# A change to a kernel

A Trainium2 kernel in raw Bass. Each change is traced through the code before it is run; then its result is given, and at the end why.

## The inputs

The reference program's inputs, by name, type and shape:

~~~text
L0_attn_a_hidden_states: float32 [8, 1024, 128]
L0_attn_a_conv_w: float32 [128, 4]
L0_attn_a_Wq: float32 [128, 64]
L0_attn_a_Wk: float32 [128, 64]
L0_attn_a_Wv: float32 [128, 128]
L0_attn_a_Wb: float32 [128, 4]
L0_attn_a_Wg: float32 [128, 128]
L0_attn_a_norm_w: float32 [32]
L0_attn_a_Wo: float32 [128, 128]
L0_attn_b_W_rkv: float32 [128, 384]
L0_attn_b_b_rkv: float32 [384]
L0_attn_b_W_o: float32 [128, 128]
L0_attn_b_b_o: float32 [128]
L0_attn_b_nu_log: float32 [128]
L0_attn_b_gamma_log: float32 [128]
L0_ffn_router_w: float32 [8, 128]
L0_ffn_w_fc: float32 [8, 128, 512]
L0_ffn_b_fc: float32 [8, 512]
L0_ffn_w_proj: float32 [8, 512, 128]
L0_ffn_b_proj: float32 [8, 128]
~~~

## The kernel

This version passes the check below. Parts that the changes do not touch are left out, as marked.

~~~python
from contextlib import ExitStack
import concourse.bass as bass
from concourse import mybir
F32 = mybir.dt.float32
F32R = mybir.dt.float32r
U32 = mybir.dt.uint32
ALU = mybir.AluOpType
ACT = mybir.ActivationFunctionType
AXX = mybir.AxisListType.X
P = 128
D = 128
HEADS = 4
# ... lines 13 to 16 left out
C = 32
Q = P // C
SUB = 16
# ... lines 20 to 23 left out
def bc(ap, axis, n):
    v = ap.unsqueeze(axis)
    shape = list(v.shape)
    shape[axis] = n
    return v.to_broadcast(shape)
class Chain:
    def __init__(self, eng, sem):
        self.eng, self.sem, self.base, self.k = eng, sem, 0, 0
    def mark(self, ins):
        ins.then_inc(self.sem, 1)
        self.k += 1
        return self.k
    def link(self, ins):
        self.mark(ins)
        self.wait()
    def wait(self, k=None):
        self.eng.wait_ge(self.sem, self.base + (self.k if k is None else k))
    def enter(self, i, per):
        self.done, self.per, self.k = self.base + self.k, per, 0
        self.base = i * per + self.done
    def leave(self, n):
        assert self.k == self.per, f"{self.k} links in the body, {self.per} stated"
        self.base, self.k = self.done + n * self.per, 0
def hybrid_kernel(nc, ap, out, phases=4):
    assert phases == 4
    B, L, _ = ap["hidden"].shape
    NB = B * L // P
    BPB = L // P
    E, _, HID = ap["w_fc"].shape
    HC = HID // P
    GB = 4
    GT = GB * P
    NT = (2 * B * L - E) // GT + E
    CAP = B * L + GT
    SPARE = E * CAP
    ROW = D + 2 * E
    TO = D + E
# ... lines 61 to 64 left out
    GPB = BPB // GB
    assert GPB == 2 and B == 2 * Q and L == B * P
    CG = BPB // 2
# ... lines 68 to 72 left out
    with ctx:
        delta_ctx = ExitStack()
        def sb(name, shape, dt=F32):
            return ctx.enter_context(nc.sbuf_tensor(name, [P] + shape, dt))
        def sb1(name, shape, dt=F32):
            return delta_ctx.enter_context(nc.sbuf_tensor(name, [P] + shape, dt))
        def sem(name):
            return ctx.enter_context(nc.semaphore(name))
        ps = ctx.enter_context(nc.psum_tensor("ps", [P, 8, 512], F32))
        x = sb("x", [NB, D])
        ident = sb("ident", [P])
# ... lines 84 to 86 left out
        neg_half = sb("neg_half", [NB])
        e_col = sb("e_col", [1])
        iota8 = sb("iota8", [E])
        ids = sb("ids", [NB])
        first = sb("first", [E])
        restart = sb("restart", [E, BPB])
# ... lines 93 to 95 left out
        ones_row = sb("ones_row", [P])
# ... lines 97 to 107 left out
        router = sb("router", [P])
        routerT = sb("routerT", [E])
# ... lines 110 to 117 stand in the diff
        mv = sb("mv", [BPB, 2])
        unused = sb("unused", [1])
# ... lines 120 to 125 stand in the diff
        kqv = sb1("kqv", [BPB, G0])
        gs = sb1("gs", [4, BPB, HEADS * DV])
        th = sb1("th", [BPB, HEADS])
        beta = sb1("beta", [BPB, HEADS])
# ... lines 130 to 136 left out
        kT = sb1("kT", [CG, P])
        qT = sb1("qT", [3, CG, P])
        kqm = sb1("kqm", [CG, 2, 2, P])
        gp = sb1("gp", [3, BPB, HEADS, C])
# ... lines 141 to 148 stand in the diff
        wT = sb1("wT", [2, CG, P])
        vp = sb1("vp", [2, 2, HEADS * DV])
        S = sb1("S", [2, Q, 2 * DV])
        oq = sb1("oq", [2, 2, HEADS * DV])
# ... lines 153 to 156 left out
        def flat(v):
            return v.rearrange("p s t -> p (s t)")
        def diagonal_blocks(t, i, what):
            start, dims = {
                "ml": (0, [[C, i], [1, i]]),
                "row": (C * i, [[1, i]]),
                "row out": (i, [[C, i]]),
            }[what]
# ... lines 165 to 188 stand in the diff
        t_end = sb("t_end", [E])
        t_at = sb("t_at", [E])
# ... lines 191 to 222 left out
        xs = nc.dram_tensor("xs", [SPARE + GT, ROW], F32, kind="Internal").ap()
        res = [nc.dram_tensor(f"res{m}", [2 * B * L, D], F32, kind="Internal").ap() for m in range(2)]
        SEMS = {}
        def s(name):
            if name not in SEMS:
                SEMS[name] = sem(name)
            return SEMS[name]
        block = ctx.enter_context(nc.Block())
        x_g = x[:, :, :].rearrange("p (g c r) d -> p g c r d", c=CG, r=2)
        L_VAR, L_RSTD, L_Y, L_T, L_CONV = 1, 2, 4, 9, 32
        A_PROJ, A_NORM, A_KN, A_R, A_KQT, A_GRAM = 0, 8, 20, 22, 26, 33
# ... lines 234 to 242 stand in the diff
        N_W = 17
        N_PREP = 2 * E
# ... lines 245 to 254 left out
        def _(sp):
# ... lines 256 to 278 left out
            for k in range(N_PREP):
                e, kind = divmod(k, 2)
                sp.wait_ge(s("p_lo"), k + 1)
                sp.dma_start(wblob[e, :, kind * 2 * HID:(kind + 1) * 2 * HID],
                             hl[:, :, :].rearrange("p z f -> p (z f)").bitcast(F32)).then_inc(s("p_out"), 16)
# ... lines 284 to 286 left out
            with nc.allow_non_contiguous_dma(reason="64 bytes a partition and expert, once"):
                sp.dma_start(wblob.rearrange("e p w -> p e w")[:, :, 4 * HID:WB], cst[:, :, :]).then_inc(s("p_cst"), 16)
            sp.wait_ge(s("fillers"), 1)
            sp.dma_start(xs[SPARE:SPARE + GT, :].rearrange("(p j) c -> p j c", j=GB), filler[:, :, :]).then_inc(s("spare"), 16)
            def moe_sync(m):
                def sm(name):
                    return s(f"moe_{name}")
# ... lines 294 to 299 left out
                for p in range(2):
                    sp.wait_ge(sm(f"sent{p}"), 16 * 2 * BPB * (B // 2) * (m + 1))
                if m == 0:
                    sp.wait_ge(s("p_out"), 16 * N_PREP)
# ... lines 304 to 341 left out
        def _(pool):
# ... lines 343 to 350 left out
            pool.affine_select(out=ident[:, :], in_=ident[:, :], compare_op=ALU.not_equal, fill=1.0,
                               base=0, pattern=[[-1, P]], channel_multiplier=1)
            t_diag = t_p[:, :, :]
            pool.affine_select(out=t_diag, in_=t_diag, compare_op=ALU.not_equal, fill=1.0,
                               base=0, pattern=[[1, C], [-1, C]], channel_multiplier=0)
# ... lines 356 to 368 left out
            pool.affine_select(out=before[:, :], in_=before[:, :], compare_op=ALU.is_ge, fill=0.0,
                               base=-1, pattern=[[1, P]], channel_multiplier=-1)
# ... lines 371 to 373 left out
            ch.link(pool.affine_select(out=cst[:, :, E:2 * E], in_=cst[:, :, E:2 * E], compare_op=ALU.not_equal, fill=1.0,
                                       base=0, pattern=[[1, E], [-1, E]], channel_multiplier=0))
            ch.eng.sem_inc(s("fillers"), 1)
            for q in range(Q):
                r = slice(C * q, C * q + C)
                ins = pool.affine_select(out=m_p[r, :], in_=m_p[r, :], compare_op=ALU.is_ge, fill=0.0,
                                         base=0, pattern=[[1, C]], channel_multiplier=-1)
            ch.link(ins)
            ch.eng.sem_inc(s("consts"), 1)
            def stage_l(g, t):
                if t == L_RSTD:
                    pool.wait_ge(s("d_var"), g + 1)
                    pool.tensor_tensor(rstd[:, :], rstd[:, :], neg_half[:, 0:BPB], ALU.pow).then_inc(s("d_rstd"), 1)
            def stage_a(g, t):
                if t == A_NORM + 5:
                    pool.wait_ge(s("d_ss"), g + 1)
                    pool.tensor_tensor(rn[:, :, :], ss[:, :, :],
                                       neg_half[:, 0:2 * HEADS * BPB].rearrange("p (n h) -> p n h", n=BPB),
                                       ALU.pow).then_inc(s("d_rn"), 1)
            def post(g, half, t):
                k = t - POST[half]
                if k == 0:
                    gs4 = gs[:, g % 4, half * GB:(half + 1) * GB, :].rearrange("p n (h d) -> p (n h) d", d=DV)
                    pool.wait_ge(s("d_kqv"), (g + 1) * BPB)
                    pool.tensor_tensor(gs4, gs4, bc(normw[:, :], 1, GB * HEADS), ALU.mult).then_inc(s("d_gw"), 1)
                if k == 2:
# ... lines 400 to 405 stand in the diff
            ch.link(pool.tensor_scalar(lam[:, 2:3], lam[:, 2:3], -1.0, None, ALU.mult))
            ch.link(pool.tensor_tensor(lam[:, 1:2], e_col[:, :], lam[:, 1:2], ALU.pow))
            pool.tensor_scalar(lam[:, 1:2], lam[:, 1:2], -1.0, None, ALU.add)
            pool.tensor_tensor(lam[:, 0:1], e_col[:, :], lam[:, 2:3], ALU.pow)
            pool.tensor_scalar(half_br[:, :], b_rkv[:, 0:1], 0.5, None, ALU.mult).then_inc(s("lam_ready"), 1)
            for i in range(-3, B + 1):
# ... lines 412 to 417 stand in the diff
                        stage_a(i + 2, t)
                    if 0 <= i + 3 < B:
                        stage_l(i + 3, t)
# ... lines 421 to 439 stand in the diff
                for t in range(m * NT, (m + 1) * NT):
                    pool.wait_ge(sm("row"), t + 1)
                    for j in range(GB):
# ... lines 443 to 449 stand in the diff
            with pool.Fori(0, B) as b:
                pool.wait_ge(s("l_var"), b + 1)
                pool.tensor_tensor(rstd[:, :], rstd[:, :], neg_half[:, 0:BPB], ALU.pow).then_inc(s("l_rstd"), 1)
            route_pool(1)
            moe_pool(1)
        @block.vector
        def _(ve):
# ... lines 457 to 463 stand in the diff
                carry_wait()
                for j in range(nb):
                    ins = ve.bn_aggr(mv[:, j, :], stats[:, j, :])
                ch.link(ins)
                ve.tensor_scalar(rstd[:, 0:nb], mv[:, 0:nb, 1], LN_EPS, None, ALU.add).then_inc(s(var_sem), 1)
            def normalise(n0, nb, rstd_sem, rstd_at, y_sem):
                ve.wait_ge(s(rstd_sem), rstd_at)
                for j in range(nb):
                    ve.tensor_scalar(y[:, j, :], x[:, bass.ds(n0 + j, 1), :].rearrange("p a c -> p (a c)"),
                                     mv[:, j, 0:1], rstd[:, j:j + 1], ALU.subtract, ALU.mult).then_inc(s(y_sem), 1)
            marks = {}
            def stage_l(g, t):
# ... lines 476 to 481 left out
                if 0 <= r < 2:
# ... lines 483 to 489 left out
                    else:
                        ch.wait(marks["conv"])
# ... lines 492 to 496 left out
            def stage_a(g, t):
# ... lines 498 to 503 left out
                if t == A_NORM + 4:
                    ch.wait(marks["ss"])
                    ve.tensor_scalar(ss[:, :, :], ss[:, :, :], NORM_MIN_SQ, None, ALU.max).then_inc(s("d_ss"), 1)
                for k, (dst, c0, h0) in enumerate(((kn[:, g % 3], 0, 0), (qn[:, :, :], KW, HEADS))):
                    if t == A_KN + k:
                        ve.wait_ge(s("d_rn"), g + 1)
                        ve.tensor_tensor(dst.rearrange("p n (h d) -> p n h d", d=DK),
                                         kqv[:, :, c0:c0 + KW].rearrange("p n (h d) -> p n h d", d=DK),
                                         bc(rn[:, :, h0:h0 + HEADS], 3, DK), ALU.mult).then_inc(s("d_kn"), 1)
# ... lines 513 to 515 left out
                for half in range(GPB):
                    hb = slice(half * GB, (half + 1) * GB)
                    if t == A_R + 1 + half:
                        ch.wait(marks["beta"])
# ... lines 520 to 524 left out
                if t == A_R + 3:
                    ve.wait_ge(s("d_kn"), 2 * g + 1)
                    ve.tensor_tensor(R[:, g % 2, :, :, DV:RH], kn[:, g % 3].rearrange("p n (h d) -> p n h d", d=DK),
                                     bc(beta[:, :, :], 3, DK), ALU.mult).then_inc(s("d_R"), 1)
                c, odd = divmod(t - A_GRAM, 2)
                if 0 <= c < CG and not odd:
# ... lines 531 to 535 left out
                    ve.tensor_tensor(gp[:, g % 3, both].rearrange("p n (a h) t -> p (n a) h t", h=2), grams[:, :, :, 1],
                                     bc(bc(m_p[:, :], 1, 2), 1, 4), ALU.mult).then_inc(s("d_gp"), 1)
            def row_of_inverse(g, t, step):
# ... lines 539 to 542 left out
                if 1 <= i < C and step == 0:
                    if i == 1:
                        ve.wait_ge(s("d_np"), g + 1)
                    else:
                        ch.wait(marks["row"])
# ... lines 548 to 554 left out
                if 1 <= i < C and step == 1:
                    ch.wait(marks["prod"])
# ... lines 557 to 561 left out
            def stage_b(g, t):
                if t == B_TC:
                    ch.wait(marks["row"])
# ... lines 565 to 568 left out
            def stage_c(g, t):
                c, k = divmod(t, C_STEP)
                if c < CG:
                    at = g * CG + c
# ... lines 573 to 575 left out
                    if k == 1:
                        ve.wait_ge(s("d_ws"), at + 1)
                        ve.wait_ge(s("d_uw"), at + 1)
                        ve.tensor_tensor(by_pair(vp[:, at % 2]), by_pair(u[:, g % 2, both]), ps[:, 0:4, WS0:WS0 + 2 * DV],
                                         ALU.subtract).then_inc(s("d_vp"), 1)
                    if k == 3 and at + 1 < NCK:
                        ve.wait_ge(s("d_kv"), at + 1)
# ... lines 583 to 587 left out
                    if k == 5:
                        ve.wait_ge(s("d_pv"), at + 1)
                        ve.wait_ge(s("d_oq"), at + 1)
# ... lines 591 to 593 left out
            def post(g, half, t):
# ... lines 595 to 607 left out
                if k == 5:
                    ch.wait(marks["gs"])
                    ve.wait_ge(s("d_ro"), g * GPB + half + 1)
                    ve.tensor_tensor(o4.rearrange("p n (h d) -> p (n h) d", d=DV),
                                     gs4.rearrange("p n (h d) -> p (n h) d", d=DV),
                                     bc(ro[:, half], 2, DV), ALU.mult).then_inc(s("d_og"), 1)
                if k == 8:
                    ve.wait_ge(s("d_out"), g * GPB + half + 1)
# ... lines 616 to 621 stand in the diff
                    k += (i + 2) * E
                    ve.wait_ge(s("p_hi"), k + 1)
                    ve.tensor_tensor(hl[:, 1, :], raw[:, k % 2, :], hl[:, 0, :].bitcast(F32), ALU.subtract)\
# ... lines 625 to 627 left out
            for h in range(2):
                ch.link(ve.tensor_reduce(mcol[:, h, :], by_head[:, h], AXX, ALU.add))
                ve.tensor_reduce(head_of[:, h, 0:1], mcol[:, h, :], AXX, ALU.add).then_inc(s("masks"), 1)
            ve.memset(S[:, 0], 0.0).then_inc(s("d_S"), 1)
            for i in range(-3, B + 1):
                for t in range(SLOTS):
# ... lines 634 to 638 left out
                        stage_c(i, t)
                    if inverse:
# ... lines 641 to 646 stand in the diff
                        stage_b(i + 1, t)
                    if 0 <= i + 2 < B:
                        stage_a(i + 2, t)
                    if 0 <= i + 3 < B:
                        stage_l(i + 3, t)
# ... lines 652 to 708 stand in the diff
                    ch.link(ve.tensor_tensor(n_e[:, :], last, first[:, :], ALU.subtract))
                    ch.link(ve.tensor_tensor(over[:, :, :], bc(steps[:, :], 1, E), bc(n_e[:, :], 2, B * L // GT), ALU.is_lt))
                    ch.link(ve.tensor_reduce(t_e[:, :], over[:, :, :], AXX, ALU.add))
                    ch.link(ve.tensor_tensor_scan(t_end[:, :], ones_row[:, 0:E], t_e[:, :], 0.0, ALU.mult, ALU.add))
# ... lines 713 to 719 left out
                    ch.link(ve.tensor_scalar(row0[:, :], row0[:, :], float(-SPARE), None, ALU.add))
                    ch.link(ve.scalar_tensor_tensor(in_f[:, :, :], bc(tiles[:, :], 2, E), float(GT), bc(row0[:, :], 1, NT + 1),
                                                    ALU.mult, ALU.add))
                    ch.link(ve.tensor_tensor(in_f[:, :, :], in_f[:, :, :], in_e[:, :, :], ALU.mult))
# ... lines 724 to 737 stand in the diff
                    return s(f"moe_{name}")
                def tokens_low(t):
# ... lines 740 to 763 left out
                def rows(t):
# ... lines 765 to 767 left out
                    ve.tensor_tensor(orow[:, t % 2], ps[:, 6, :].rearrange("p (j c) -> p j c", j=GB),
                                     bc(wts[:, t % IR, :, 0], 2, D), ALU.mult).then_inc(sm("row"), 1)
# ... lines 770 to 781 left out
            ve.wait_ge(s("d_x"), GPB * B)
# ... lines 783 to 791 left out
            def linrec_vector():
# ... lines 793 to 798 left out
                def batch(b, p, first=False, last=False):
# ... lines 800 to 814 left out
                    ch.wait()
# ... lines 816 to 853 left out
        def _(act):
# ... lines 855 to 866 left out
            def stage_l(g, t):
                for r in range(2):
# ... lines 869 to 879 left out
                    if t == L_CONV + 4 * r + 4:
                        act.wait_ge(s("d_conv"), g * GPB + r + 1)
                        act.wait_ge(s("d_proj"), g * BPB)
                        act.activation(hS[:, :, r].rearrange("p c j t -> p j c t"),
                                       hT[:, r].rearrange("p j (c t) -> p j c t", t=C), ACT.Silu).then_inc(s("d_h"), 1)
# ... lines 885 to 928 left out
            def turned_w(g, c):
                act.wait_ge(s("d_wT"), g * CG + c + 1)
                act.copy(wT[:, g % 2, c, :], ps[:, BK_O, 0:P]).then_inc(s("d_wTs"), 1)
            def stage_c(g, t):
                c, k = divmod(t, C_STEP)
                if c < CG and k == 1:
                    at = g * CG + c
                    act.wait_ge(s("d_vp"), at + 1)
                    if at >= 2:
                        act.wait_ge(s("d_o"), at - 1)
# ... lines 939 to 946 left out
            def post(g, half, t):
# ... lines 948 to 951 left out
                    act.activation(osq[:, :, :], o[:, g % 2, half * GB:(half + 1) * GB, :], ACT.Square).then_inc(s("d_osq"), 1)
# ... lines 953 to 958 stand in the diff
                    k += (i + 2) * E
                    act.wait_ge(s(f"p_in{k % 2}"), 16 * (k // 2 + 1))
                    if k >= 1:
                        act.wait_ge(s("p_out"), 16 * k)
                    act.copy(hl[:, 0, :], raw[:, k % 2, :]).then_inc(s("p_hi"), 1)
            for i in range(-3, B + 1):
                for t in range(SLOTS):
                    prep_high(i, t)
                    if 0 <= i < B:
# ... lines 968 to 973 stand in the diff
                    if 0 <= i + 1 < B:
# ... lines 975 to 979 left out
                    if i == -3 and t == L_T + GPB:
                        act.wait_ge(s("setup_T"), 1)
                        act.copy(routerT[:, :], ps[:, 0, 0:E])
                        act.wait_ge(s("fillers"), 1)
# ... lines 984 to 997 stand in the diff
                def tokens_high(t):
# ... lines 999 to 1001 left out
                    act.copy(yTh[:, t % 2, :], ps[:, 4, :]).then_inc(sm("yh"), 1)
# ... lines 1003 to 1021 left out
                for t in range(t0, t1 + 1):
                    if t + 1 < t1:
                        tokens_high(t + 1)
                    for c in range(HC):
                        if t < t1:
# ... lines 1027 to 1033 stand in the diff
                    for half in range(GPB):
                        act.wait_ge(s("l_T"), b * GPB + half + 1)
                        act.copy(l_yT[:, half * GT:(half + 1) * GT].rearrange("p (j c t) -> p c j t", j=Q, t=C),
                                 ps[:, half, :].rearrange("p (c j t) -> p c j t", c=CG, t=C)).then_inc(s("l_yT"), 1)
# ... lines 1038 to 1048 left out
                    act.activation(l_r[p], l_r[p], ACT.Identity, bias=l_const[:, 1:2], scale=0.5).then_inc(s("l_r"), 1)
                    act.wait_ge(s("l_den"), b + 1)
                    act.activation(flat(l_u2), flat(l_u2), ACT.Identity, bias=l_const[:, 0:1]).then_inc(s("l_eps"), 1)
# ... lines 1052 to 1060 left out
        def _(pe):
# ... lines 1062 to 1107 left out
            def apply(g, late, t):
                for k in range(2):
                    c = 2 * late + k
                    at = g * CG + c
                    if t == UW[late][k]:
                        pe.wait_ge(s("d_R"), g + 1)
                        pe.wait_ge(s("d_inv"), g + 1)
                        pe.wait_ge(s("d_uw"), at)
# ... lines 1116 to 1124 left out
                    if t == UW[late][k] + 2:
                        pe.wait_ge(s("d_uw"), at + 1)
                        pe.wait_ge(s("d_wTs"), at)
# ... lines 1128 to 1130 left out
            def stage_c(g, t):
# ... lines 1132 to 1134 left out
                at = g * CG + c
                if k == 0:
                    pe.wait_ge(s("d_S"), at + 1)
                    pe.wait_ge(s("d_wTs"), at + 1)
                    pe.wait_ge(s("d_oq"), at)
# ... lines 1140 to 1146 left out
                if k == 2:
                    pe.wait_ge(s("d_vp"), at + 1)
                    pe.wait_ge(s("d_oq"), at + 1)
# ... lines 1150 to 1158 left out
                    pe.wait_ge(s("d_o"), at)
                    pe.wait_ge(s("d_wTs"), g * CG + min(c + 2, CG))
                    for n in range(2):
                        for h in range(HEADS):
                            k0 = n * P + h * DV
                            for j in range(Q):
                                ins = pe.matmul(ps[rows_of(j), BK_O, k0:k0 + DV], gp[rows_of(j), g % 3, 2 * c + n, h, :],
                                                vp[rows_of(j), at % 2, n, h * DV:h * DV + DV], start=True, stop=True,
                                                skip_group_check=True)
                    ins.then_inc(s("d_pv"), 1)
# ... lines 1169 to 1174 stand in the diff
                        ins = pe.transpose(ps[:, BK_P, j * P:(j + 1) * P], o[:, g % 2, half * GB + j, :], ident[:, :])
                    ins.then_inc(s("d_oT"), 1)
                if k == 7:
                    pe.wait_ge(s("d_oTs"), g * GPB + half + 1)
                    for j in range(GB):
# ... lines 1180 to 1191 stand in the diff
                    if 0 <= i + 1 < B:
                        apply(i + 1, 0, t)
# ... lines 1194 to 1197 left out
                    if i == -3 and t == L_T + GPB:
                        pe.wait_ge(s("w_in"), 16 * N_W)
                        pe.transpose(ps[:, 0, 0:E], router[0:E, :], ident[0:E, 0:E])
                        pe.transpose(ps[:, 0, 128:128 + E * HC], bfc_rows[0:E * HC, :], ident[0:E * HC, 0:E * HC])
                        pe.transpose(ps[:, 0, 256:256 + E], bpr_rows[0:E, :], ident[0:E, 0:E])\
# ... lines 1203 to 1233 stand in the diff
                def turn(t):
                    pe.wait_ge(sm(f"x{t % XB}"), 16 * (t // XB + 1))
# ... lines 1236 to 1273 left out
                for t in range(t0, t1 + 2):
# ... lines 1275 to 1277 left out
                        up(t)
                    if t >= t0 + 2:
# ... lines 1280 to 1286 stand in the diff
                    for half in range(GPB):
                        if not (type(b) is int and b < 2):
# ... lines 1289 to 1345 left out
~~~

## The check

Each version is built for the chip and then run in the instruction-level simulator with its race detector on. The run must end, and the outputs must be finite and agree with the reference within bounds. A version can fail by a data race, a semaphore race, a deadlock, NaN or inf, wrong values, a read of memory that it has not written, or a refusal by the build. The simulator fills memory that was never written with NaN and refuses most reads of bytes that still belong to an earlier tile.

## Change 1, to the kernel above

~~~diff
--- before.py
+++ after.py
@@ -110,8 +110,6 @@
         bfc_rows = sb("bfc_rows", [P])
         bpr_rows = sb("bpr_rows", [P])
         cst = sb("cst", [E, 2 * E])
-        raw = sb("raw", [2, HID])
-        hl = sb("hl", [2, HID], F32R)
         before = sb("before", [P])
         half_br = sb("half_br", [1])
         stats = sb("stats", [BPB, 6])
@@ -120,6 +118,31 @@
         pool_unused = sb("pool_unused", [4])
         rstd = sb("rstd", [BPB])
         y = sb("y", [BPB, D])
+        r_stats = sb("r_stats", [BPB, 6])
+        r_mv = sb("r_mv", [BPB, 2])
+        r_rstd = sb("r_rstd", [BPB])
+        prep_ctx = ExitStack()
+        raw = prep_ctx.enter_context(nc.sbuf_tensor("raw", [P, 2, HID], F32))
+        hl = prep_ctx.enter_context(nc.sbuf_tensor("hl", [P, 2, HID], F32R))
+        prep_ctx.close()
+        yTf = sb("yTf", [L])
+        lg = sb("lg", [BPB, E])
+        top = sb("top", [BPB, 8])
+        idx = sb("idx", [BPB, 8], U32)
+        idxf = sb("idxf", [BPB, 2])
+        dlt = sb("dlt", [BPB])
+        tnh = sb("tnh", [BPB])
+        w12 = sb("w12", [2, BPB])
+        oh = sb("oh", [2, BPB, E])
+        ohw = sb("ohw", [2, BPB, E])
+        hit = sb("hit", [BPB, E])
+        tot = sb("tot", [E, BPB])
+        run = sb("run", [2, E, BPB])
+        pos = sb("pos", [E, BPB])
+        at = sb("at", [2, BPB, E])
+        slot = sb("slot", [2, BPB])
+        slot_u = sb("slot_u", [2, 2, BPB], U32)
+        ysc = sb("ysc", [2, BPB, ROW])
         yT = sb1("yT", [2, 2, Q, 3 + P])
         hT = sb1("hT", [2, Q, P])
         hS = sb1("hS", [CG, 2, Q, C])
@@ -141,8 +164,9 @@
         n_c = sb1("n_c", [BPB, HEADS, C])
         n_p = sb1("n_p", [C, C])
         t_p = sb1("t_p", [C, C])
-        prod = sb1("prod", [2, SUB, SUB])
-        prod2 = sb1("prod2", [SUB, C])
+        prod_all = sb1("prod", [2 * SUB * SUB])
+        prod = prod_all[:, :].rearrange("p (b m l) -> p b m l", b=2, m=SUB)
+        prod2 = prod_all[:, :].rearrange("p (m l) -> p m l", m=SUB)
         t_c = sb1("t_c", [BPB, HEADS, C])
         u = sb1("u", [2, BPB, HEADS * DV])
         wk = sb1("wk", [2, 2, KW])
@@ -165,24 +189,6 @@
             return bass.AP(tensor=t[:, :, :].tensor, offset=t[:, :, :].offset + start,
                            ap=[list(t[:, :, :].ap[0]), [SUB * C + SUB, 2]] + dims)
         delta_ctx.close()
-        ysc = sb("ysc", [2, BPB, ROW])
-        yTf = sb("yTf", [L])
-        lg = sb("lg", [BPB, E])
-        top = sb("top", [BPB, 8])
-        idx = sb("idx", [BPB, 8], U32)
-        idxf = sb("idxf", [BPB, 2])
-        dlt = sb("dlt", [BPB])
-        tnh = sb("tnh", [BPB])
-        w12 = sb("w12", [2, BPB])
-        oh = sb("oh", [2, BPB, E])
-        ohw = sb("ohw", [2, BPB, E])
-        hit = sb("hit", [BPB, E])
-        tot = sb("tot", [E, BPB])
-        run = sb("run", [2, E, BPB])
-        pos = sb("pos", [E, BPB])
-        at = sb("at", [2, BPB, E])
-        slot = sb("slot", [2, BPB])
-        slot_u = sb("slot_u", [2, 2, BPB], U32)
         n_e = sb("n_e", [E])
         over = sb("over", [E, B * L // GT])
         t_e = sb("t_e", [E])
@@ -234,9 +240,13 @@
         B_INV, B_TC = 1, 32
         C_STEP = 10
         UW = ((34, 37), (9, 13))
-        POST = (17, 1)
+        POST = (28, 1)
+        R_VAR, R_RSTD, R_Y, R_T, R_LG, R_CHOOSE, R_TANH, R_RANK, R_WEIGH, R_PLACE = 10, 11, 13, 15, 17, 18, 19, 19, 20, 21
+        R_SEND = (24, 28, 32, 36)
         SLOTS = 42
         BK_O, BK_P, BK_B, BK_A = 4, 5, 6, 7
+        def route_banks(g):
+            return (BK_P,) * 4 if g < B else (0, 1, 2, 3)
         WS0, QS0, KV0 = 0, 2 * DV, 0
         def rows_of(k):
             return slice(C * k, C * k + C)
@@ -400,6 +410,21 @@
                     pool.wait_ge(s("d_oss"), g * GPB + half + 1)
                     pool.tensor_tensor(ro[:, half], ro[:, half], neg_half[:, 0:GB * HEADS], ALU.pow)\
                         .then_inc(s("d_ro"), 1)
+            def route_power(g):
+                pool.wait_ge(s("moe_var"), g + 1)
+                pool.tensor_tensor(r_rstd[:, :], r_rstd[:, :], neg_half[:, 0:BPB], ALU.pow).then_inc(s("moe_rstd"), 1)
+            def send(g, n):
+                pool.wait_ge(s("moe_slot"), g + 1)
+                for k in range(2):
+                    pool.indirect_dma_start(
+                        xs[:, :], bass.IndirectOffsetOnAxis(slot_u[:, g % 2, k, n:n + 1], 0),
+                        ysc[:, g % 2, n, :], None).then_inc(s(f"moe_sent{g % 2}"), 16)
+            def stage_r(g, t):
+                if t == R_RSTD:
+                    route_power(g)
+                for n in range(BPB):
+                    if t == R_SEND[n // 2] + n % 2:
+                        send(g, n)
             pool.wait_ge(s("w_in"), 16 * N_W)
             pool.tensor_tensor(lam[:, 2:3], e_col[:, :], nu_col[:, :], ALU.pow)
             ch.link(pool.tensor_tensor(lam[:, 1:2], nu_col[:, :], ga_col[:, :], ALU.add))
@@ -412,6 +437,7 @@
                 for t in range(SLOTS):
                     if 0 <= i - 1 < B:
                         post(i - 1, 1, t)
+                        stage_r(i - 1, t)
                     if 0 <= i < B:
                         post(i, 0, t)
                     if 0 <= i + 2 < B:
@@ -421,19 +447,12 @@
             def route_pool(m):
                 def sm(name):
                     return s(f"moe_{name}")
-                def power(g):
-                    pool.wait_ge(sm("var"), g + 1)
-                    pool.tensor_tensor(rstd[:, :], rstd[:, :], neg_half[:, 0:BPB], ALU.pow).then_inc(sm("rstd"), 1)
-                power(m * B)
+                route_power(m * B)
                 for g in range(m * B, (m + 1) * B):
                     if (g + 1) % B:
-                        power(g + 1)
-                    pool.wait_ge(sm("slot"), g + 1)
-                    for k in range(2):
-                        for n in range(BPB):
-                            pool.indirect_dma_start(
-                                xs[:, :], bass.IndirectOffsetOnAxis(slot_u[:, g % 2, k, n:n + 1], 0),
-                                ysc[:, g % 2, n, :], None).then_inc(sm(f"sent{g % 2}"), 16)
+                        route_power(g + 1)
+                    for n in range(BPB):
+                        send(g, n)
             def moe_pool(m):
                 def sm(name):
                     return s(f"moe_{name}")
@@ -443,7 +462,6 @@
                         pool.indirect_dma_start(
                             res[m][:, :], bass.IndirectOffsetOnAxis(idt[:, t % IR, j:j + 1], 0),
                             orow[:, t % 2, j, :], None, bounds_check=2 * B * L - 1, oob_is_err=False).then_inc(sm(f"put{t % 2}"), 16)
-            route_pool(0)
             moe_pool(0)
             pool.memset(l_const[:, 1:2], 0.5)
             pool.memset(l_const[:, 0:1], 1e-6).then_inc(s("l_consts"), 1)
@@ -457,7 +475,7 @@
             ch = Chain(ve, s("ve_chain"))
             def carry_wait():
                 ve.memset(unused[:, :], 0.0)
-            def variances(n0, nb, var_sem):
+            def variances(n0, nb, var_sem, stats=stats, mv=mv, rstd=rstd):
                 for j in range(nb):
                     ins = ve.bn_stats(stats[:, j, :], x[:, bass.ds(n0 + j, 1), :].rearrange("p a c -> p (a c)"))
                 ch.link(ins)
@@ -616,6 +634,73 @@
                     xg = x[:, g * BPB + half * GB:g * BPB + (half + 1) * GB, :]
                     ve.tensor_tensor(xg, xg, ps[:, BK_P, :].rearrange("p (n c) -> p n c", n=GB), ALU.add)\
                         .then_inc(s("d_x"), 1)
+            def route_variances(g):
+                variances(g % B * BPB, BPB, "moe_var", r_stats, r_mv, r_rstd)
+            def normal(g):
+                ve.wait_ge(s("moe_rstd"), g + 1)
+                if g >= 2:
+                    ve.wait_ge(s(f"moe_sent{g % 2}"), 16 * 2 * BPB * (g // 2))
+                for j in range(BPB):
+                    ve.tensor_scalar(ysc[:, g % 2, j, 0:D], x[:, g % B * BPB + j, :], r_mv[:, j, 0:1], r_rstd[:, j:j + 1],
+                                     ALU.subtract, ALU.mult).then_inc(s("moe_y"), 1)
+            def choose(g):
+                ve.wait_ge(s("moe_lg"), g + 1)
+                ch.link(ve.tensor_copy(lg[:, :, :], ps[:, route_banks(g)[2], 0:BPB * E].rearrange("p (n e) -> p n e", n=BPB)))
+                for j in range(BPB):
+                    ins = ve.max(top[:, j, :], lg[:, j, :])
+                ch.link(ins)
+                for j in range(BPB):
+                    ins = ve.max_index(idx[:, j, :], top[:, j, :], lg[:, j, :])
+                k = ch.mark(ins)
+                ve.tensor_tensor(dlt[:, :], top[:, :, 1], top[:, :, 0], ALU.subtract).then_inc(s("moe_dlt"), 1)
+                ch.wait(k)
+                ch.link(ve.tensor_copy(idxf[:, :, :], idx[:, :, 0:2]))
+                for k in range(2):
+                    ins = ve.tensor_tensor(oh[:, k], bc(iota8[:, :], 1, BPB), bc(idxf[:, :, k], 2, E), ALU.is_equal)
+                ch.link(ins)
+                ve.tensor_tensor(hit[:, :, :], oh[:, 0], oh[:, 1], ALU.add).then_inc(s("moe_hit"), 1)
+            def weigh(g):
+                ve.wait_ge(s("moe_tanh"), g + 1)
+                ve.tensor_scalar(w12[:, 0, :], tnh[:, :], -0.5, 0.5, ALU.mult, ALU.add)
+                ch.link(ve.tensor_scalar(w12[:, 1, :], tnh[:, :], 0.5, 0.5, ALU.mult, ALU.add))
+                for k in range(2):
+                    ins = ve.tensor_tensor(ohw[:, k], oh[:, k], bc(w12[:, k, :], 2, E), ALU.mult)
+                ch.link(ins)
+                ch.mark(ve.tensor_tensor(ysc[:, g % 2, :, D:D + E], ohw[:, 0], ohw[:, 1], ALU.add))
+                ch.mark(ve.scalar_tensor_tensor(ysc[:, g % 2, :, TO:TO + E], oh[:, 1], float(B * L),
+                                                bc(ids[:, g % B * BPB:(g % B + 1) * BPB], 2, E), ALU.mult, ALU.add))
+            def place(g):
+                ve.wait_ge(s("moe_rank"), g + 1)
+                total = ps[:, route_banks(g)[3], BPB * E:2 * BPB * E].rearrange("p (n e) -> p e n", n=BPB)
+                ch.link(ve.tensor_copy(tot[:, :, :], total))
+                base = first[:, :] if g % B == 0 else run[:, 1 - g % 2, :, BPB - 1]
+                ch.link(ve.tensor_tensor(tot[:, :, 0], tot[:, :, 0], base, ALU.add))
+                ch.link(ve.tensor_tensor_scan(run[:, g % 2].rearrange("p e n -> p (e n)"),
+                                              restart[:, :, :].rearrange("p e n -> p (e n)"),
+                                              tot[:, :, :].rearrange("p e n -> p (e n)"), 0.0, ALU.mult, ALU.add))
+                ch.link(ve.tensor_tensor(pos[:, :, :], run[:, g % 2], total, ALU.subtract))
+                ch.link(ve.tensor_tensor(pos[:, :, :], pos[:, :, :],
+                                         ps[:, route_banks(g)[3], 0:BPB * E].rearrange("p (n e) -> p e n", n=BPB), ALU.add))
+                ch.link(ve.tensor_tensor(at[:, :, :, :], oh[:, :, :, :],
+                                         bc(pos[:, :, :].rearrange("p e n -> p n e"), 1, 2), ALU.mult))
+                ch.link(ve.tensor_reduce(slot[:, :, :], at[:, :, :, :], AXX, ALU.add))
+                if g >= 2:
+                    ve.wait_ge(s(f"moe_sent{g % 2}"), 16 * 2 * BPB * (g // 2))
+                ve.tensor_copy(slot_u[:, g % 2], slot[:, :, :]).then_inc(s("moe_slot"), 1)
+            def stage_r(g, t):
+                if t == R_VAR:
+                    if g == 0:
+                        ve.wait_ge(s("p_out"), 16 * N_PREP)
+                    ve.wait_ge(s("d_x"), (g + 1) * GPB)
+                    route_variances(g)
+                if t == R_Y:
+                    normal(g)
+                if t == R_CHOOSE:
+                    choose(g)
+                if t == R_WEIGH:
+                    weigh(g)
+                if t == R_PLACE:
+                    place(g)
             def prep_low(i, t):
                 k, left = divmod(t - 2, 5)
                 if i in (-2, -1) and left == 0 and 0 <= k < E:
@@ -641,6 +726,7 @@
                         row_of_inverse(i + 1, t, 1)
                     if 0 <= i - 1 < B:
                         post(i - 1, 1, t)
+                        stage_r(i - 1, t)
                     if state:
                         post(i, 0, t)
                     if inverse:
@@ -652,57 +738,6 @@
             def route_vector(m):
                 def sm(name):
                     return s(f"moe_{name}")
-                def normal(g):
-                    ve.wait_ge(sm("rstd"), g + 1)
-                    if g >= 2:
-                        ve.wait_ge(sm(f"sent{g % 2}"), 16 * 2 * BPB * (g // 2))
-                    for j in range(BPB):
-                        ve.tensor_scalar(ysc[:, g % 2, j, 0:D], x[:, g % B * BPB + j, :], mv[:, j, 0:1], rstd[:, j:j + 1],
-                                         ALU.subtract, ALU.mult).then_inc(sm("y"), 1)
-                def choose(g):
-                    ve.wait_ge(sm("lg"), g + 1)
-                    ch.link(ve.tensor_copy(lg[:, :, :], ps[:, 2, 0:BPB * E].rearrange("p (n e) -> p n e", n=BPB)))
-                    for j in range(BPB):
-                        ins = ve.max(top[:, j, :], lg[:, j, :])
-                    ch.link(ins)
-                    for j in range(BPB):
-                        ins = ve.max_index(idx[:, j, :], top[:, j, :], lg[:, j, :])
-                    k = ch.mark(ins)
-                    ve.tensor_tensor(dlt[:, :], top[:, :, 1], top[:, :, 0], ALU.subtract).then_inc(sm("dlt"), 1)
-                    ch.wait(k)
-                    ch.link(ve.tensor_copy(idxf[:, :, :], idx[:, :, 0:2]))
-                    for k in range(2):
-                        ins = ve.tensor_tensor(oh[:, k], bc(iota8[:, :], 1, BPB), bc(idxf[:, :, k], 2, E), ALU.is_equal)
-                    ch.link(ins)
-                    ve.tensor_tensor(hit[:, :, :], oh[:, 0], oh[:, 1], ALU.add).then_inc(sm("hit"), 1)
-                def weigh(g):
-                    ve.wait_ge(sm("tanh"), g + 1)
-                    ve.tensor_scalar(w12[:, 0, :], tnh[:, :], -0.5, 0.5, ALU.mult, ALU.add)
-                    ch.link(ve.tensor_scalar(w12[:, 1, :], tnh[:, :], 0.5, 0.5, ALU.mult, ALU.add))
-                    for k in range(2):
-                        ins = ve.tensor_tensor(ohw[:, k], oh[:, k], bc(w12[:, k, :], 2, E), ALU.mult)
-                    ch.link(ins)
-                    ch.mark(ve.tensor_tensor(ysc[:, g % 2, :, D:D + E], ohw[:, 0], ohw[:, 1], ALU.add))
-                    ch.mark(ve.scalar_tensor_tensor(ysc[:, g % 2, :, TO:TO + E], oh[:, 1], float(B * L),
-                                                    bc(ids[:, g % B * BPB:(g % B + 1) * BPB], 2, E), ALU.mult, ALU.add))
-                def place(g):
-                    ve.wait_ge(sm("rank"), g + 1)
-                    total = ps[:, 3, BPB * E:2 * BPB * E].rearrange("p (n e) -> p e n", n=BPB)
-                    ch.link(ve.tensor_copy(tot[:, :, :], total))
-                    base = first[:, :] if g % B == 0 else run[:, 1 - g % 2, :, BPB - 1]
-                    ch.link(ve.tensor_tensor(tot[:, :, 0], tot[:, :, 0], base, ALU.add))
-                    ch.link(ve.tensor_tensor_scan(run[:, g % 2].rearrange("p e n -> p (e n)"),
-                                                  restart[:, :, :].rearrange("p e n -> p (e n)"),
-                                                  tot[:, :, :].rearrange("p e n -> p (e n)"), 0.0, ALU.mult, ALU.add))
-                    ch.link(ve.tensor_tensor(pos[:, :, :], run[:, g % 2], total, ALU.subtract))
-                    ch.link(ve.tensor_tensor(pos[:, :, :], pos[:, :, :],
-                                             ps[:, 3, 0:BPB * E].rearrange("p (n e) -> p e n", n=BPB), ALU.add))
-                    ch.link(ve.tensor_tensor(at[:, :, :, :], oh[:, :, :, :],
-                                             bc(pos[:, :, :].rearrange("p e n -> p n e"), 1, 2), ALU.mult))
-                    ch.link(ve.tensor_reduce(slot[:, :, :], at[:, :, :, :], AXX, ALU.add))
-                    if g >= 2:
-                        ve.wait_ge(sm(f"sent{g % 2}"), 16 * 2 * BPB * (g // 2))
-                    ve.tensor_copy(slot_u[:, g % 2], slot[:, :, :]).then_inc(sm("slot"), 1)
                 def table():
                     last = run[:, 1 - B % 2, :, BPB - 1]
                     ve.tensor_copy(end_u[:, :], last).then_inc(sm("ends"), 1)
@@ -724,14 +759,13 @@
                     ch.link(ve.tensor_reduce(tab[:, 0], in_f[:, :, :], AXX, ALU.add))
                     ch.link(ve.tensor_scalar(tab[:, 0], tab[:, 0], float(SPARE), None, ALU.add))
                     ve.tensor_copy(tab_u[:, :, :], tab[:, :, :]).then_inc(sm("tab"), 1)
-                if m == 0:
-                    ch.link(ve.memset(ysc[:, :, :, :], 0.0))
-                for g in range(m * B, (m + 1) * B):
-                    variances(g % B * BPB, BPB, "moe_var")
-                    normal(g)
-                    choose(g)
-                    weigh(g)
-                    place(g)
+                if m == 1:
+                    for g in range(B, 2 * B):
+                        route_variances(g)
+                        normal(g)
+                        choose(g)
+                        weigh(g)
+                        place(g)
                 table()
             def moe_vector(m):
                 def sm(name):
@@ -953,6 +987,18 @@
                 if k == 6:
                     act.wait_ge(s("d_oT"), g * GPB + half + 1)
                     act.copy(oT[:, :], ps[:, BK_P, :]).then_inc(s("d_oTs"), 1)
+            def route_turned(g):
+                for half in range(GPB):
+                    act.wait_ge(s("moe_yT"), g * GPB + half + 1)
+                    act.copy(yTf[:, half * GT:(half + 1) * GT], ps[:, route_banks(g)[half], :]).then_inc(s("moe_yf"), 1)
+            def route_tanh(g):
+                act.wait_ge(s("moe_dlt"), g + 1)
+                act.activation(tnh[:, :], dlt[:, :], ACT.Tanh, scale=0.5).then_inc(s("moe_tanh"), 1)
+            def stage_r(g, t):
+                if t == R_T:
+                    route_turned(g)
+                if t == R_TANH:
+                    route_tanh(g)
             def prep_high(i, t):
                 k, left = divmod(t - 2, 5)
                 if i in (-2, -1) and left == 0 and 0 <= k < E:
@@ -968,6 +1014,7 @@
                         stage_c(i, t)
                     if 0 <= i - 1 < B:
                         post(i - 1, 1, t)
+                        stage_r(i - 1, t)
                     if 0 <= i < B:
                         post(i, 0, t)
                         apply(i, 1, t)
@@ -984,14 +1031,9 @@
                         act.copy(cst[:, :, 0:HC], ps[:, 0, 128:128 + E * HC].rearrange("p (e c) -> p e c", e=E))
                         act.copy(cst[:, :, HC], ps[:, 0, 256:256 + E]).then_inc(s("setup_sb"), 1)
             def route_scalar(m):
-                def sm(name):
-                    return s(f"moe_{name}")
                 for g in range(m * B, (m + 1) * B):
-                    for half in range(GPB):
-                        act.wait_ge(sm("yT"), g * GPB + half + 1)
-                        act.copy(yTf[:, half * GT:(half + 1) * GT], ps[:, half, :]).then_inc(sm("yf"), 1)
-                    act.wait_ge(sm("dlt"), g + 1)
-                    act.activation(tnh[:, :], dlt[:, :], ACT.Tanh, scale=0.5).then_inc(sm("tanh"), 1)
+                    route_turned(g)
+                    route_tanh(g)
             def moe_scalar(m):
                 def sm(name):
                     return s(f"moe_{name}")
@@ -1027,7 +1069,6 @@
                             hidden(t, c)
                     if t > t0:
                         outputs(t - 1)
-            route_scalar(0)
             moe_scalar(0)
             def linrec_scalar():
                 def batch(b, p):
@@ -1169,6 +1210,7 @@
             def post(g, half, t):
                 k = t - POST[half]
                 if k == 6:
+                    pe.wait_ge(s("moe_slot"), g if half == 0 else max(g - 1, 0))
                     pe.wait_ge(s("d_og"), g * GPB + half + 1)
                     pe.wait_ge(s("d_x"), g * GPB + half)
                     for j in range(GB):
@@ -1180,12 +1222,48 @@
                         ins = pe.matmul(ps[:, BK_P, j * P:(j + 1) * P], oT[:, j * P:(j + 1) * P], wo[:, :],
                                         start=True, stop=True)
                     ins.then_inc(s("d_out"), 1)
+            def route_turn(g):
+                for half in range(GPB):
+                    if g < B:
+                        pe.wait_ge(s("moe_yf"), g * GPB + half)
+                        pe.wait_ge(s("d_x"), (g + 1) * GPB)
+                    else:
+                        pe.wait_ge(s("moe_yf"), (g - 1) * GPB + half + 1)
+                    for j in range(GB):
+                        n = half * GB + j
+                        pe.wait_ge(s("moe_y"), g * BPB + n + 1)
+                        ins = pe.transpose(ps[:, route_banks(g)[half], j * P:(j + 1) * P], ysc[:, g % 2, n, 0:D], ident[:, :])
+                    ins.then_inc(s("moe_yT"), 1)
+            def route_logits(g):
+                for half in range(GPB):
+                    pe.wait_ge(s("moe_yf"), g * GPB + half + 1)
+                    for j in range(GB):
+                        n = half * GB + j
+                        ins = pe.matmul(ps[:, route_banks(g)[2], n * E:(n + 1) * E], yTf[:, n * P:(n + 1) * P], routerT[:, :],
+                                        start=True, stop=True)
+                ins.then_inc(s("moe_lg"), 1)
+            def route_ranks(g):
+                pe.wait_ge(s("moe_hit"), g + 1)
+                if g >= 1:
+                    pe.wait_ge(s("moe_slot"), g)
+                flat = hit[:, :, :].rearrange("p n e -> p (n e)")
+                pe.matmul(ps[:, route_banks(g)[3], 0:BPB * E], before[:, :], flat, start=True, stop=True)
+                pe.matmul(ps[:, route_banks(g)[3], BPB * E:2 * BPB * E], ones_row[:, :], flat, start=True, stop=True)\
+                    .then_inc(s("moe_rank"), 1)
+            def stage_r(g, t):
+                if t == R_T:
+                    route_turn(g)
+                if t == R_LG:
+                    route_logits(g)
+                if t == R_RANK:
+                    route_ranks(g)
             for i in range(-3, B + 1):
                 for t in range(SLOTS):
                     if 0 <= i < B:
                         stage_c(i, t)
                     if 0 <= i - 1 < B:
                         post(i - 1, 1, t)
+                        stage_r(i - 1, t)
                     if 0 <= i < B:
                         post(i, 0, t)
                         apply(i, 1, t)
@@ -1203,31 +1281,10 @@
                             .then_inc(s("setup_T"), 1)
                         pe.wait_ge(s("setup_sb"), 1)
             def route_tensor(m):
-                def sm(name):
-                    return s(f"moe_{name}")
                 for g in range(m * B, (m + 1) * B):
-                    for half in range(GPB):
-                        if g >= 1:
-                            pe.wait_ge(sm("yf"), (g - 1) * GPB + half + 1)
-                        for j in range(GB):
-                            n = half * GB + j
-                            pe.wait_ge(sm("y"), g * BPB + n + 1)
-                            ins = pe.transpose(ps[:, half, j * P:(j + 1) * P], ysc[:, g % 2, n, 0:D], ident[:, :])
-                        ins.then_inc(sm("yT"), 1)
-                    for half in range(GPB):
-                        pe.wait_ge(sm("yf"), g * GPB + half + 1)
-                        for j in range(GB):
-                            n = half * GB + j
-                            ins = pe.matmul(ps[:, 2, n * E:(n + 1) * E], yTf[:, n * P:(n + 1) * P], routerT[:, :],
-                                            start=True, stop=True)
-                    ins.then_inc(sm("lg"), 1)
-                    pe.wait_ge(sm("hit"), g + 1)
-                    if g >= 1:
-                        pe.wait_ge(sm("slot"), g)
-                    flat = hit[:, :, :].rearrange("p n e -> p (n e)")
-                    pe.matmul(ps[:, 3, 0:BPB * E], before[:, :], flat, start=True, stop=True)
-                    pe.matmul(ps[:, 3, BPB * E:2 * BPB * E], ones_row[:, :], flat, start=True, stop=True)\
-                        .then_inc(sm("rank"), 1)
+                    route_turn(g)
+                    route_logits(g)
+                    route_ranks(g)
             def moe_tensor(m):
                 def sm(name):
                     return s(f"moe_{name}")
@@ -1280,7 +1337,6 @@
                         back(t - 2)
                     if t0 < t <= t1:
                         down(t - 1)
-            route_tensor(0)
             moe_tensor(0)
             def linrec_tensor():
                 def front(b):
~~~

### Trace

1. The diff in order.
   - `raw` and `hl` move to `prep_ctx`, closed at once, so `yTf`, `lg`, … `ysc` reuse their bytes. `r_stats`, `r_mv`, `r_rstd` are new.
   - `prod` and `prod2` share one buffer of 512 elements.
   - The route buffers move from after `delta_ctx.close()` to before the delta buffers.
   - `POST` goes from (17, 1) to (28, 1). `R_*` slots and `route_banks(g)` are new: bank 5 four times for g < B, else banks 0 to 3.
   - Pool: `route_power`, `send`, `stage_r`; `route_pool(0)` is dropped.
   - Vector: the route functions enter the main loop; the memset of `ysc` is dropped; `table()` stays.
   - Scalar: `route_turned`, `route_tanh`. PE: a `moe_slot` wait in `post`; `route_turn`, `route_logits`, `route_ranks`.

2. Constants. Q = 4, so B = 8, L = 1024, BPB = 8, GPB = 2, GB = 4. The note "64 bytes a partition and expert" over 2E fp32 gives E = 8. Hence ROW = 144 and TO = 136.

3. Do the reused bytes of `raw` and `hl` meet a live reader? The last `hl` readers are SP's DMAs, counted by `p_out`. At g = 0, `stage_r` runs `ve.wait_ge(s("p_out"), 16 * N_PREP)` before `route_variances`. ACT writes `yTf` only after `moe_yT`, which follows `moe_y` from the Vector engine; `tnh` follows `moe_dlt`. `raw` is read by ACT and Vector before `p_lo`, and the DMA waits for `p_lo`. Every write to the region lies behind that one wait, so the alias is ordered.

4. Does dropping the memset leave `ysc` columns unwritten? `normal` writes 0:128, `weigh` writes 128:136 and 136:144. All 144 columns are written before `send`, and `place`'s links wait for the two marks in `weigh`. Closed.

5. Does the shared `prod` break the inverse? Both views hold 512 elements. Step 0 of a row waits on `marks["row"]` and step 1 on `marks["prod"]`. The lines that use `prod2` are left out; the printed waits put each row's reduction before the next row's product.

6. Ring of `ysc` and `slot_u`. At g = 2 `normal` waits `moe_sent0 >= 256`; group 0 makes 16 DMAs of 16, which is 256. At g = 7 the wait is 768 on `moe_sent1`, from groups 1, 3, 5. SP later waits for 1024 on each parity, which eight groups give. Counts agree, and each wait asks for the complete count then issued, as the Trainium skill's DMA page requires.

7. Could the slots deadlock? For group g = i − 1: variance at 10 (Vector), power at 11 (Pool), normal at 13, turn at 15 (PE, ACT), logits at 17, choose at 18, tanh and ranks at 19, weigh at 20, place at 21, send from 24 to 37. Each wait is met by an earlier slot, or at 15 by PE and ACT alternating by half. `post(i, 0)` at 34 waits `moe_slot >= i`, met by slot 21 of the same iteration. No cycle appears.

8. Bank 5 against `post`. Half 1 of group g adds into x at slot 9, and `route_turn` waits `d_x >= (g + 1) * GPB`. Half 0 of group g + 1 waits `moe_slot >= g + 1`, after `place` read the bank. Half 1's weaker count `max(g - 1, 0)` is covered by the same group's half 0 on the same queue. That boundary holds.

9. Bank 5 inside the route, g = 0. `route_turn` half 0: `moe_yf >= 0`, four transposes fill columns 0:512, `moe_yT` = 1. ACT copies and `moe_yf` becomes 1. Half 1 waits `moe_yf >= 1`, four transposes refill the same 512 columns, `moe_yT` = 2. ACT then waits for 2 and starts `act.copy(yTf[:, 512:1024], ps[:, 5, :])`, after which `moe_yf` becomes 2.

10. Does `route_logits(0)` wait for that second copy before writing bank 5? Its loop is `for half in range(GPB): pe.wait_ge(s("moe_yf"), g * GPB + half + 1)` with the four matmuls inside. For half 0 the wait is `moe_yf >= 1`, already met within `route_turn`. The matmuls for n = 0..3 then write `ps[:, 5, 0:32]`. Only the trip half = 1 waits for 2. So PE may overwrite columns 0:32 of bank 5 while ACT still has to read them. In the old code logits went to bank 2 and transposes to banks 0 and 1, so the per-half wait was enough there; for g >= B it still is.

11. Can other PE waits between slots 15 and 17 order it? In middle iterations `apply(i, 1, 15)` waits `d_wTs >= at` with c = 3, and some `stage_c` lines are left out. Take the last trip: i = 8, g = 7. There `stage_c`, `post(i, 0)` and `apply(i, 1)` are guarded by `0 <= i < B`, `apply(i + 1, ...)` by `0 <= i + 1 < B`. The printed PE path is just `route_turn(7)` followed by `route_logits(7)`. The first logits wait is `moe_yf >= 15`, satisfied before half 1's transposes; ACT's copy raises it to 16. No printed line separates the matmuls from the copy.

12. The memory effect. PE writes in program order, so the matmuls follow the transposes, but ACT's read is another engine. The Trainium skill's PSUM page says a TensorE write and a ScalarE read of one bank and quadrant together raise a collision, with no arbitration, and that engines need a semaphore guard by bank. Here the same bytes are also contested.

13. The remaining places. `route_ranks` waits `moe_hit`, which comes after the linked copy of the logits, so bank 5 is free then. `moe_tensor(0)` reaches its banks through SP's wait for `moe_sent`, which follows every group's `place`. For space, about 17 KB is added against roughly 10 KB reclaimed if HID is 512; the total cannot be formed. Neither adds a fault.

14. Forecast. The unordered pair is ACT's copy of the second transposed half and PE's first four logits matmuls, both on bank 5. It arises in the first routed group and is plainly unguarded in the last. The race detector should report it before any wrong value is compared.

Verdict before the run: it fails with a data race (chance of passing: 4 in 100).

### Result

The version failed with a data race.

~~~text
PsumBankConflict: PSUM bank conflict (core 0): PE WRITE(ps) and the earlier Activation READ(ps) both use PSUM bank 5, partitions 0-31, and nothing orders them: the earlier instruction is Activation instruction #213 and engine PE is only synchronized with Activation instructions through #212.
Prior Instruction I-11649 : ACT TensorCopy wait:S[moe_yT]>=2 out=[dt.float32@yTf_set+512:[[1024, 128], [1, 512]]] in=[dt.float32@ps_set+2560:[[4096, 128], [1, 512]]]  update:S[moe_yf]++1
Current Instruction I-15563 :  PE Matmult wait:S[moe_yf]>=1 out=[dt.float32@ps_set+2560:[[4096, 128], [1, 8]]] in=[dt.float32@routerT_set:[[8, 128], [1, 8]], dt.float32@yTf_set:[[1024, 128], [1, 128]]] start_tensor_calc=True stop_tensor_calc=True tile_size=(128, 128) tile_position=(0, 0) 
~~~

## Trying a fix

Step 10 found this. The ACT copy waiting for `moe_yT` >= 2 (I-11649, Activation #213) reads bank 5 into `yTf` from element 512. The PE matmul I-15563, waiting only for `moe_yf` >= 1, is ordered through #212. A repair must hold PE until `moe_yf` reaches `(g + 1) * GPB` wherever the banks coincide.

~~~diff
--- before.py
+++ after.py
@@ -1236,4 +1236,6 @@
                     ins.then_inc(s("moe_yT"), 1)
             def route_logits(g):
+                if g < B:
+                    pe.wait_ge(s("moe_yf"), (g + 1) * GPB)
                 for half in range(GPB):
                     pe.wait_ge(s("moe_yf"), g * GPB + half + 1)
~~~

For g = 0 PE now waits for `moe_yf` >= 2, for g = 7 for 16, so both ACT copies end before logits touch bank 5. The copies sit at slot 15 and need only the transposes already issued, so no cycle arises. Ranks follow `moe_hit`, and `post` follows `moe_slot`. Groups from B on keep separate banks. The remaining risk is a left-out user of bank 5 in slots 15 to 21, or a later fault hidden by this early stop. Chance of passing: 80 in 100.

The patched version passed the check.

The run confirms that holding PE for both ACT copies closes the race, and it shows no second fault; the patched version was not run on a chip. The patch cures the fault: it gives up only the overlap of the first four logits matmuls with the second copy, which the shared bank forbids. For g < B the old per-half wait is now redundant. A wait at the end of `route_turn` for g < B would serve equally.

## Why change 1 failed

The rule comes from the message and the Trainium skill's PSUM page: a TensorE write and a ScalarE read in one bank and quadrant must be ordered. In the earlier passing kernel the transposes used banks 0 and 1 and the logits bank 2, so the per-half wait was enough. The page says the hardware does not arbitrate, so a chip could be harmed too: a collision error, and wrong data in the copy (not run).

The trace in hindsight. Steps 9 and 10 decided it, and both hold.

Step 5 is false in "Step 0 of a row waits on `marks["row"]`": for i == 1 the code waits on `d_np`, and only later rows wait on the mark. That step also rested on left-out lines for the uses of `prod2`.

Step 13's space figure left HID as an "if"; the input list gives it, since `L0_ffn_w_fc` is [8, 128, 512].

The patched version differs from the failing one only in the added wait before the logits, so its pass settles for the simulator the doubts about the `raw` and `hl` alias, the shared `prod`, space, deadlock and the `post` boundary on bank 5.

To carry over. When a change folds several PSUM tiles into one bank, recheck each wait that assumed separate banks: a TensorE write must be ordered after every earlier ScalarE or VectorE access to the same bank and quadrant, not only after the copy that supplies its operand.
